# A change to a kernel

A Trainium2 kernel in raw Bass for eight cores. Each change is traced through the code before it is run; then its result is given, and at the end why.

## The inputs

From the reference program:

~~~python
kernel_name = 'mk_cond_resid_d1_seqx_r2_9ccacd'
_drawn_inputs = setup_inputs
def setup_inputs(seed: int=0):
    np.random.seed(seed)
    _w = jnp.asarray
    def _rec_inputs():
        import jax
        import jax.numpy as jnp
        _rk = jax.random.key(seed)
        x = -0.000125 + 0.9999 * jax.random.normal(jax.random.fold_in(_rk, 1), (4, 1024, 512), jnp.float32)
        _lenS = 1024 - jax.random.randint(jax.random.fold_in(_rk, 7), (4,), 0, max(1, 1024 // 4) + 1, jnp.int32)
        _lenS2 = 1024 - jax.random.randint(jax.random.fold_in(_rk, 8), (4,), 0, max(1, 1024 // 4) + 1, jnp.int32)
        cond_1024 = 0.00782532 + 1.00527 * jax.random.normal(jax.random.fold_in(_rk, 11), (4, 512), jnp.float32)
        return (x, cond_1024)
    x, cond_1024 = _rec_inputs()
    def _L0_cond_setup():
        import jax, jax.numpy as jnp
        import numpy as np
        NHID = 512
        NHEAD = 16
        HEAD_DIM = 64
        B, L = (8, 2048)
        key = jax.random.key(seed)
        ks = jax.random.split(key, 12)
        s_in = 1.0 / np.sqrt(NHID)
        s_o = 1.0 / np.sqrt(NHEAD * HEAD_DIM)
        return {'x': jax.random.normal(ks[0], (B, L, NHID), dtype=jnp.float32), 'ax': jax.random.normal(ks[1], (B, NHID), dtype=jnp.float32), 'WQ_w': jax.random.normal(ks[2], (NHID, NHEAD * HEAD_DIM), dtype=jnp.float32) * s_in, 'WQ_b': jnp.zeros((NHEAD * HEAD_DIM,), dtype=jnp.float32), 'WK_w': jax.random.normal(ks[3], (NHID, NHEAD * HEAD_DIM), dtype=jnp.float32) * s_in, 'WK_b': jnp.zeros((NHEAD * HEAD_DIM,), dtype=jnp.float32), 'WV_w': jax.random.normal(ks[4], (NHID, NHEAD * HEAD_DIM), dtype=jnp.float32) * s_in, 'WV_b': jnp.zeros((NHEAD * HEAD_DIM,), dtype=jnp.float32), 'WO_w': jax.random.normal(ks[5], (NHEAD * HEAD_DIM, NHID), dtype=jnp.float32) * s_o, 'WO_b': jnp.zeros((NHID,), dtype=jnp.float32)}
    _L0_cond_all = _L0_cond_setup()
    _L0_cond_in = {k: v for k, v in _L0_cond_all.items() if k in ('WQ_w', 'WQ_b', 'WK_w', 'WK_b', 'WV_w', 'WV_b', 'WO_w', 'WO_b')}
    del _L0_cond_all
    return {'x': x, 'cond_1024': cond_1024, 'L0_cond_WQ_w': _L0_cond_in['WQ_w'], 'L0_cond_WQ_b': _L0_cond_in['WQ_b'], 'L0_cond_WK_w': _L0_cond_in['WK_w'], 'L0_cond_WK_b': _L0_cond_in['WK_b'], 'L0_cond_WV_w': _L0_cond_in['WV_w'], 'L0_cond_WV_b': _L0_cond_in['WV_b'], 'L0_cond_WO_w': _L0_cond_in['WO_w'], 'L0_cond_WO_b': _L0_cond_in['WO_b']}
def setup_inputs(seed=0):
    import zlib
    import numpy as np
    out = dict(_drawn_inputs(seed))
    spreads = {'L0_cond_WQ_b': (0.0, 0.1),
     'L0_cond_WK_b': (0.0, 0.1),
     'L0_cond_WV_b': (0.0, 0.301),
     'L0_cond_WO_b': (0.0, 0.1)}
    factors = {}
    for name, (base, spread) in spreads.items():
        noise = np.random.default_rng([zlib.crc32(name.encode()), seed]).standard_normal(out[name].shape)
        drawn = base * np.exp(spread * noise) if base else spread * noise
        out[name] = jnp.asarray(drawn.astype(out[name].dtype))
    for name, factor in factors.items():
        out[name] = (out[name] * factor).astype(out[name].dtype)
    return out
~~~

## The kernel

This version passes the check below.

~~~python
from contextlib import ExitStack
from itertools import islice
import concourse.bass as bass
from concourse import mybir
F32 = mybir.dt.float32
F32R = mybir.dt.float32r
ALU = mybir.AluOpType
AX = mybir.AxisListType
ACT = mybir.ActivationFunctionType
P = 128
CORES = 8
BATCHES = 4
TOK = 512
HALF = TOK // 2
C = 512
KC = C // P
HEADS = 16
HD = 64
CH = HEADS * HD
NC = CH // P
LANES = P // HEADS
STRIP = 32
GROUPS = P // STRIP
GT = HALF // GROUPS
BANK = 512
TAPS = 3
XCOLS = HALF + 2
XPAD = 264
SCALE = HD ** -0.5
RING = 8
S_SLOTS = 4
V_SLOTS = 4
PAIRS = 3
VALS = 4
TILES = TOK // P
X_PIECES = (KC, 1)
X_DONE = (0, X_PIECES[0])
WARM = 10
WARM_BETWEEN = 2
ITEMS = [(w, c) for c in range(NC) for w in "kq"] + [("v", c) for c in range(NC)]
ITEMS += [("o", c) for c in range(NC)] + [("x", t) for t in range(TILES)]
ORDER = {item: n for n, item in enumerate(ITEMS)}
SPLIT = [i for i in ITEMS if i[0] in "kqo"]
DVE_LOW = [("k", 0), ("q", 0)]
POOL_LOW = [i for i in SPLIT if i not in DVE_LOW]
LAST_COLS = (slice(0, C // 2), slice(C // 2, C))
SUMMED = 7
FIRST_COLLECTS = 1 + NC - SUMMED
POOL_COND = [4, 5, 6, 7]
DVE_COND = [c for c in range(NC) if c not in POOL_COND]
DVE_SUMS = [(1, 0), (1, NC - 1)]
def build(nc, xT, wts, cond_rows, bo_rows, biases_in, tables_in, out):
    with ExitStack() as ctx:
        def sb(name, shape, dt=F32):
            return ctx.enter_context(nc.sbuf_tensor(name, shape, dt))
        def ps(name, shape):
            return ctx.enter_context(nc.psum_tensor(name, shape, F32))
        def sem(name):
            return ctx.enter_context(nc.semaphore(name))
        w_hi = {w: sb(f"w{w}_hi", [P, NC, C], F32R) for w in "kqo"}
        w_lo = {w: sb(f"w{w}_lo", [P, NC, C], F32R) for w in "kqo"}
        raw = sb("raw", [P, RING, C])
        x_raw = sb("x_raw", [P, 2, KC, XPAD])
        x_hi, x_lo = sb("x_hi", [P, 2, KC, XCOLS], F32R), sb("x_lo", [P, 2, KC, XCOLS], F32R)
        keys = sb("keys", [P, NC, TOK + 2])
        first_score_term = sb("first_score_term", [P, TAPS + 1, HALF])
        score_terms_apart = sb("score_terms_apart", [P, S_SLOTS - 2, TAPS, HALF])
        score_term = [first_score_term[:], score_terms_apart[:, 0], score_terms_apart[:, 1],
                      x_raw[:, 0].rearrange("p k n -> p (k n)")[:, 0:TAPS * HALF].rearrange("p (j n) -> p j n", j=TAPS)]
        value_terms_apart = sb("value_terms_apart", [P, V_SLOTS - 1, TAPS, HALF])
        value_term = [value_terms_apart[:, n] for n in range(V_SLOTS - 1)]
        value_term.append(x_raw[:, 1].rearrange("p k n -> p (k n)")[:, 0:TAPS * HALF].rearrange("p (j n) -> p j n", j=TAPS))
        peak = sb("peak", [P, GT])
        expd = sb("expd", [P, TAPS + 1, GT])
        norm = sb("norm", [P, GT])
        whole_alpha = sb("whole_alpha", [P, TAPS, GT])
        group_alpha = sb("group_alpha", [P, TAPS, GT], F32R)
        pair_value = sb("pair_value", [P, PAIRS, HALF])
        value = sb("value", [P, VALS, HALF])
        att0_hi, att0_lo = sb("att0_hi", [P, NC, HALF], F32R), sb("att0_lo", [P, NC, HALF], F32R)
        att_hi = [att0_hi[:], w_hi["k"].rearrange("p c n -> p (c n)")[:, 0:NC * HALF].rearrange("p (c n) -> p c n", c=NC)]
        att_lo = [att0_lo[:], w_lo["k"].rearrange("p c n -> p (c n)")[:, 0:NC * HALF].rearrange("p (c n) -> p c n", c=NC)]
        cond = sb("cond", [P, C])
        biases = sb("biases", [P, 3, NC])
        bq, bk, bv = (biases[:, n, :] for n in range(3))
        tables = sb("tables", [P, STRIP + 1 + P + GROUPS])
        collect = tables[:, 0:STRIP + 1]
        low_rows = collect[:, STRIP:STRIP + 1]
        strip_spread = tables[:, STRIP + 1:STRIP + 1 + P]
        in_strip = tables[:, STRIP + 1 + P:STRIP + 1 + P + GROUPS]
        spread = sb("spread", [P, GROUPS, P], F32R)
        neg_bk = sb("neg_bk", [P, NC])
        neg_cond_key = sb("neg_cond_key", [P, NC])
        cond_key = sb("cond_key", [P, NC])
        cond_value = sb("cond_value", [P, NC])
        cond_value_biased = sb("cond_value_biased", [P, NC])
        key_to_value = sb("key_to_value", [P, NC])
        warm = att0_lo[:, 0, 0:P]
        warm_exp = value[:, 0, 0:1]
        ps_k = [ps(f"ps_k{n}", [P, C]) for n in range(2)]
        ps_q = [ps(f"ps_q{n}", [P, C]) for n in range(2)]
        ps_s = ps("ps_s", [P, 2 * C])
        ps_o0 = [ps(f"ps_o{n}", [P, C]) for n in range(2)]
        ps_o = [ps_o0[0], ps_q[0], ps_k[0], ps_k[1]]
        logits = [ps_o0[h][:, 0:(TAPS + 1) * GT].rearrange("p (j n) -> p j n", j=TAPS + 1) for h in range(2)]
        inverse = [ps_o0[h][:, (TAPS + 1) * GT:(TAPS + 2) * GT] for h in range(2)]
        high_alpha = [ps_o0[h][:, (TAPS + 2) * GT:(2 * TAPS + 2) * GT].rearrange("p (j n) -> p j n", j=TAPS)
                      for h in range(2)]
        cond_row = ps_o0[1][:]
        alpha = ps_s[:, 0:TAPS * HALF].rearrange("p (j n) -> p j n", j=TAPS)
        score_sum = alpha
        raw_in = [sem(f"raw_in{s}") for s in range(RING)]
        x_in = [[sem(f"x_in{h}{n}") for n in range(2)] for h in range(2)]
        small_in = sem("small_in")
        cond_in = sem("cond_in")
        tables_in_sb = sem("tables_in_sb")
        spread_ready = sem("spread_ready")
        stored = sem("stored")
        warm_set = sem("warm_set")
        w_hi_ready = sem("w_hi_ready")
        w_low_dve = sem("w_low_dve")
        w_low_pool = sem("w_low_pool")
        x_hi_ready = sem("x_hi_ready")
        x_low_ready = sem("x_low_ready")
        second_x_low_ready = sem("second_x_low_ready")
        neg_bk_ready = sem("neg_bk_ready")
        neg_cond_ready = sem("neg_cond_ready")
        k_done = sem("k_done")
        q_done = sem("q_done")
        k_ready = sem("k_ready")
        cond_row_ready = sem("cond_row_ready")
        score_term_ready = sem("score_term_ready")
        score_sum_ready = sem("score_sum_ready")
        scores_collected = sem("scores_collected")
        value_term_ready = sem("value_term_ready")
        pair_ready = sem("pair_ready")
        pool_value_ready = sem("pool_value_ready")
        alpha_ready = sem("alpha_ready")
        dve_step = sem("dve_step")
        shifted_ready = sem("shifted_ready")
        exp_ready = sem("exp_ready")
        group_alpha_ready = sem("group_alpha_ready")
        own_value_ready = sem("own_value_ready")
        cond_value_ready = sem("cond_value_ready")
        key_to_value_ready = sem("key_to_value_ready")
        pool_step = sem("pool_step")
        wv_used = sem("wv_used")
        cond_product_ready = sem("cond_product_ready")
        cond_summed = sem("cond_summed")
        att_hi_ready = sem("att_hi_ready")
        att_ready = sem("att_ready")
        resid_ready = sem("resid_ready")
        o_done = sem("o_done")
        out_ready = sem("out_ready")
        block = ctx.enter_context(nc.Block())
        HALVES = [(h, c) for h in range(2) for c in range(NC)]
        SEQ = {hc: n for n, hc in enumerate(HALVES)}
        POOL_SUMS = [hc for hc in HALVES if hc not in DVE_SUMS]
        def value_summed(h, c):
            if (h, c) in DVE_SUMS:
                return own_value_ready, DVE_SUMS.index((h, c)) + 1
            return pool_value_ready, POOL_SUMS.index((h, c)) + 1
        def low_done(item):
            if item in POOL_LOW:
                return w_low_pool, POOL_LOW.index(item) + 1
            return w_low_dve, DVE_LOW.index(item) + 1
        def cond_value_done(c):
            if c in POOL_COND:
                return cond_summed, POOL_COND.index(c) + 1
            return wv_used, DVE_COND.index(c) + 1
        def raw_slot(item):
            n = ORDER[item]
            return raw[:, n % RING, :]
        def raw_arrived(item):
            n = ORDER[item]
            return raw_in[n % RING], 16 * (n // RING + 1)
        def window(c, h):
            first = keys[:, c, h * HALF:(h + 1) * HALF]
            return bass.AP(first.tensor, first.offset, [list(first.ap[0]), [1, TAPS], [1, HALF]])
        def x_piece(h, n):
            return slice(n * KC // X_PIECES[h], (n + 1) * KC // X_PIECES[h])
        def each_tap(row, taps=TAPS):
            return row.unsqueeze(1).to_broadcast([P, taps, row.shape[-1]])
        def group(g):
            return slice(g * GT, (g + 1) * GT)
        @block.sync
        def _(sp):
            def load(item):
                n = ORDER[item]
                if n >= RING:
                    before = ITEMS[n - RING]
                    if before[0] == "v":
                        sp.wait_ge(*cond_value_done(before[1]))
                    else:
                        sp.wait_ge(*low_done(before))
                sp.dma_start(raw_slot(item), wts[item[0]][item[1]]).then_inc(raw_in[n % RING], 16)
            def load_x(h, n):
                k = slice(n * KC // 2, (n + 1) * KC // 2)
                sp.dma_start(x_raw[:, h, k, :], xT[h, n]).then_inc(x_in[h][n], 16)
            load(("k", 0))
            load_x(0, 0)
            load(("q", 0))
            load_x(0, 1)
            sp.wait_ge(x_in[0][0], 16)
            sp.dma_start(biases[:], biases_in).then_inc(small_in, 16)
            for item in ITEMS[2:]:
                load(item)
                if item == ("q", NC - 1):
                    load_x(1, 0)
                    load_x(1, 1)
                if item == ("q", 3):
                    sp.dma_start(tables[:], tables_in).then_inc(tables_in_sb, 16)
                if item == ("q", NC - 2):
                    sp.dma_start(cond[:], cond_rows).then_inc(cond_in, 16)
            for t in range(TILES - 1):
                sp.wait_ge(out_ready, t + 1)
                sp.dma_start(out[t], raw_slot(("x", t))).then_inc(stored, 16)
            for n, cols in enumerate(LAST_COLS):
                sp.wait_ge(out_ready, TILES + n)
                sp.dma_start(out[TILES - 1][:, cols], raw_slot(("x", TILES - 1))[:, cols]).then_inc(stored, 16)
            sp.wait_ge(stored, 16 * (TILES - 1 + len(LAST_COLS)))
        @block.tensor
        def _(pe):
            def three_passes(dst, stat, mov, before=(), ks=range(KC)):
                for a, b in ((0, 0), (0, 1), (1, 0)):
                    for k in ks:
                        for wait in before:
                            if wait[0] == (a, b, k):
                                pe.wait_ge(*wait[1:])
                        mm = pe.matmul(dst, stat[a](k), mov[b](k), start=(a, b, k) == (0, 0, 0),
                                       stop=(a, b, k) == (1, 0, KC - 1))
                return mm
            def warm_up(count):
                for _ in range(count):
                    pe.matmul(ps_o[0][:], warm, warm.unsqueeze(1).to_broadcast([P, C // P, P]), start=True, stop=True)
            def weights(w, c):
                return [lambda k, part=part: part[w][:, c, k * P:(k + 1) * P] for part in (w_hi, w_lo)]
            def tokens(h, cols):
                return [lambda k, part=part: part[:, h, k, cols] for part in (x_hi, x_lo)]
            X_WAITS = [((0, b, k), ready, k + 1) for b, ready in enumerate((x_hi_ready, x_low_ready)) for k in range(KC)]
            def keys_of(h, c, ks=range(KC)):
                n = SEQ[h, c]
                before = []
                if h == 0 and ks[0] == 0:
                    pe.wait_ge(w_hi_ready, SPLIT.index(("k", c)) + 1)
                    before.append(((1, 0, 0), *low_done(("k", c))))
                if n == 0:
                    before += X_WAITS
                if (h, c) == (1, 0):
                    before.append(((0, 1, 0), second_x_low_ready, 1))
                if n >= 2:
                    pe.wait_ge(k_ready, n - 1)
                cols = slice(0, XCOLS) if h == 0 else slice(1, HALF + 1)
                dst = ps_k[n % 2][:, 0:XCOLS if h == 0 else HALF]
                mm = three_passes(dst, weights("k", c), tokens(h, cols), before, ks)
                if ks[-1] == KC - 1:
                    mm.then_inc(k_done, 1)
            def queries_of(h, c, ks=range(KC)):
                n = SEQ[h, c]
                before = []
                if h == 0 and ks[0] == 0:
                    pe.wait_ge(w_hi_ready, SPLIT.index(("q", c)) + 1)
                    before.append(((1, 0, 0), *low_done(("q", c))))
                if n >= 2:
                    pe.wait_ge(score_term_ready, n - 1)
                cols = slice(1, HALF + 1) if h == 0 else slice(0, HALF)
                mm = three_passes(ps_q[n % 2][:, 0:HALF], weights("q", c), tokens(h, cols), before, ks)
                if ks[-1] == KC - 1:
                    mm.then_inc(q_done, 1)
            def collect_scores(h, c):
                n = SEQ[h, c]
                first = c == 0
                if h == 0 and c < SUMMED:
                    pe.wait_ge(tables_in_sb, 16)
                    pe.wait_ge(score_sum_ready, SUMMED - 1)
                    src, first = score_term[0], True
                else:
                    if h == 1 and c == 0:
                        pe.wait_ge(wv_used, len(DVE_COND))
                    pe.wait_ge(score_term_ready, n + 1)
                    src = score_term[n % S_SLOTS]
                taps = TAPS + 1 if first else TAPS
                for g in range(GROUPS):
                    mm = pe.matmul(logits[h][g * STRIP:(g + 1) * STRIP, 0:taps], collect[:, 0:STRIP], src[:, 0:taps, group(g)],
                                   start=first, stop=c == NC - 1)
                mm.then_inc(scores_collected, 1)
            def spread_weights(h):
                if h == 0:
                    pe.wait_ge(spread_ready, GROUPS)
                else:
                    pe.wait_ge(value_term_ready, NC)
                pe.wait_ge(group_alpha_ready, h + 1)
                for g in range(GROUPS):
                    pe.matmul(alpha[:, 0:2, group(g)], spread[:, g, :], group_alpha[:, 0:2, :], start=True, stop=True)
                for g in range(GROUPS):
                    mm = pe.matmul(alpha[:, 2, group(g)], spread[:, g, :], group_alpha[:, 2, :], start=True, stop=True)
                mm.then_inc(alpha_ready, 1)
            def output_of(h, c, t):
                pe.wait_ge(att_hi_ready, SEQ[h, c] + 1)
                if h == 0 and t == 0:
                    pe.wait_ge(w_hi_ready, SPLIT.index(("o", c)) + 1)
                    pe.wait_ge(*low_done(("o", c)))
                dst = ps_o[2 * h + t][:]
                hi, lo = (part[h][:, c, t * P:(t + 1) * P] for part in (att_hi, att_lo))
                pe.matmul(dst, hi, w_hi["o"][:, c, :], start=c == 0, stop=False)
                pe.matmul(dst, hi, w_lo["o"][:, c, :], start=False, stop=False)
                if t == 0:
                    pe.wait_ge(att_ready, SEQ[h, c] + 1)
                mm = pe.matmul(dst, lo, w_hi["o"][:, c, :], start=False, stop=c == NC - 1)
                if c == NC - 1:
                    mm.then_inc(o_done, 1)
            pe.wait_ge(warm_set, 1)
            warm_up(WARM)
            first, second = range(KC // 2), range(KC // 2, KC)
            keys_of(0, 0, first)
            warm_up(WARM_BETWEEN)
            queries_of(0, 0, first)
            keys_of(0, 0, second)
            queries_of(0, 0, second)
            for c in range(1, NC):
                keys_of(0, c)
                queries_of(0, c)
            pe.wait_ge(x_hi_ready, sum(X_PIECES))
            for c in range(NC):
                keys_of(1, c)
                if c == 0:
                    for cc in range(SUMMED - 1, NC):
                        collect_scores(0, cc)
                if c == 4:
                    for cc in range(4):
                        collect_scores(1, cc)
                if c == 7:
                    for cc in range(4, 7):
                        collect_scores(1, cc)
                if c == 2:
                    spread_weights(0)
                queries_of(1, c)
            for c in range(NC):
                output_of(0, c, 0)
                if c == 1:
                    collect_scores(1, NC - 1)
            pe.wait_ge(score_term_ready, 2 * NC)
            output_of(0, 0, 1)
            spread_weights(1)
            for c in range(1, NC - 2):
                output_of(0, c, 1)
            pe.wait_ge(k_ready, 2 * NC)
            fill = {1: NC - 2, 3: NC - 1}
            for c in range(NC - 2):
                output_of(1, c, 0)
                output_of(1, c, 1)
                if c in fill:
                    output_of(0, fill[c], 1)
            for t in range(2):
                for c in range(NC - 2, NC):
                    output_of(1, c, t)
        @block.scalar
        def _(act):
            def weight_high(item):
                w, c = item
                act.wait_ge(*raw_arrived(item))
                act.activation(w_hi[w][:, c, :], raw_slot(item), ACT.Copy).then_inc(w_hi_ready, 1)
            def x_high(h, n):
                k = x_piece(h, n)
                for part in range(2):
                    if k.start <= part * KC // 2 < k.stop:
                        act.wait_ge(x_in[h][part], 16)
                act.activation(x_hi[:, h, k, :], x_raw[:, h, k, 0:XCOLS], ACT.Copy).then_inc(x_hi_ready, 1)
            def keys_out(h, c):
                n = SEQ[h, c]
                act.wait_ge(k_done, n + 1)
                if h == 0:
                    act.activation(neg_cond_key[:, c:c + 1], ps_k[n % 2][:, 0:1], ACT.Copy,
                                   scale=-1.0).then_inc(neg_cond_ready, 1)
                    if c == 0:
                        act.wait_ge(neg_bk_ready, 1)
                    act.activation(keys[:, c, 0:1], ps_k[n % 2][:, 0:1], ACT.Identity, scale=-1.0,
                                   bias=neg_bk[:, c:c + 1])
                    act.wait_ge(neg_cond_ready, c + 1)
                    src, dst = ps_k[n % 2][:, 1:XCOLS], keys[:, c, 1:XCOLS]
                else:
                    src, dst = ps_k[n % 2][:, 0:HALF], keys[:, c, XCOLS:XCOLS + HALF]
                act.activation(dst, src, ACT.Identity, bias=neg_cond_key[:, c:c + 1]).then_inc(k_ready, 1)
            def cond_sum(c):
                act.wait_ge(cond_product_ready, POOL_COND.index(c) + 1)
                act.activation(raw_slot(("v", c)), raw_slot(("v", c)), ACT.Copy,
                               accum_out=cond_value[:, c:c + 1]).then_inc(cond_summed, 1)
            def exp_of(h):
                act.wait_ge(shifted_ready, h + 1)
                act.activation(expd[:], expd[:], ACT.Exp, scale=-SCALE).then_inc(exp_ready, 1)
            def value_high(h, c):
                act.wait_ge(*value_summed(h, c))
                if h == 0 and c == 0:
                    act.wait_ge(cond_value_ready, 1)
                act.activation(att_hi[h][:, c, :], value[:, SEQ[h, c] % VALS, :], ACT.Identity,
                               bias=cond_value_biased[:, c:c + 1]).then_inc(att_hi_ready, 1)
            act.wait_ge(warm_set, 2)
            act.activation(warm_exp, warm_exp, ACT.Exp)
            weight_high(("k", 0))
            ahead = iter(SPLIT[1:])
            x_high(0, 0)
            x_high(0, 1)
            weight_high(next(ahead))
            x_high(0, 2)
            x_high(0, 3)
            for _ in range(2):
                weight_high(next(ahead))
            for c in range(NC):
                keys_out(0, c)
                if c < NC - 2:
                    for _ in range(2):
                        weight_high(next(ahead))
                if c == 4:
                    act.wait_ge(cond_in, 16)
                    act.activation(cond_row, cond[:], ACT.Copy).then_inc(cond_row_ready, 1)
                if c == 5:
                    x_high(1, 0)
            act.wait_ge(tables_in_sb, 16)
            for g in range(GROUPS):
                act.activation(spread[:, g, :], strip_spread, ACT.Copy, scale=in_strip[:, g:g + 1]).then_inc(spread_ready, 1)
            exp_of(0)
            for c in range(NC):
                keys_out(1, c)
                if c == 0:
                    for cc in POOL_COND:
                        cond_sum(cc)
                if c >= 3:
                    value_high(0, c - 3)
                for item in islice(ahead, 2 if c == 0 else 1):
                    weight_high(item)
            value_high(0, 5)
            value_high(0, 6)
            exp_of(1)
            value_high(0, 7)
            for c in range(NC):
                value_high(1, c)
        @block.vector
        def _(dve):
            steps = [0]
            def step(ins):
                steps[0] += 1
                ins.then_inc(dve_step, 1)
                return steps[0]
            def weight_low(item):
                w, c = item
                dve.wait_ge(w_hi_ready, SPLIT.index(item) + 1)
                dve.tensor_tensor(w_lo[w][:, c, :], raw_slot(item), w_hi[w][:, c, :].bitcast(F32),
                                  ALU.subtract).then_inc(w_low_dve, 1)
            def x_low(n):
                k = x_piece(0, n)
                dve.wait_ge(x_hi_ready, n + 1)
                dve.tensor_tensor(x_lo[:, 0, k, :], x_raw[:, 0, k, 0:XCOLS], x_hi[:, 0, k, :].bitcast(F32),
                                  ALU.subtract).then_inc(x_low_ready, 1)
            def score_terms(h, c):
                n = SEQ[h, c]
                dst = score_sum if n == 0 else score_term[n % S_SLOTS][:, 0:TAPS]
                if h == 0 and c >= S_SLOTS + 1:
                    dve.wait_ge(score_sum_ready, c - S_SLOTS)
                if h == 1:
                    dve.wait_ge(scores_collected, FIRST_COLLECTS + max(c - S_SLOTS + 1, 0))
                dve.wait_ge(q_done, n + 1)
                dve.wait_ge(k_ready, n + 1)
                if n == 0:
                    dve.wait_ge(small_in, 16)
                dve.scalar_tensor_tensor(dst, each_tap(ps_q[n % 2][:, 0:HALF]),
                                         bq[:, c:c + 1], window(c, h), ALU.add, ALU.mult).then_inc(score_term_ready, 1)
            def sum_scores(c):
                dve.wait_ge(score_term_ready, c + 1)
                if c > 1:
                    dve.wait_ge(score_sum_ready, c - 1)
                dst = score_term[0][:, 0:TAPS] if c == SUMMED - 1 else score_sum
                dve.tensor_tensor(dst, score_sum, score_term[c % S_SLOTS][:, 0:TAPS],
                                  ALU.add).then_inc(score_sum_ready, 1)
            def value_terms(h, c):
                if c == 0:
                    dve.wait_ge(alpha_ready, h + 1)
                    dve.wait_ge(key_to_value_ready, 1)
                n = SEQ[h, c]
                if n >= V_SLOTS:
                    dve.wait_ge(*value_summed(*HALVES[n - V_SLOTS]))
                dve.scalar_tensor_tensor(value_term[n % V_SLOTS], window(c, h), key_to_value[:, c:c + 1], alpha,
                                         ALU.add, ALU.mult).then_inc(value_term_ready, 1)
            def own_value(h, c):
                dve.wait_ge(value_term_ready, SEQ[h, c] + 1)
                if SEQ[h, c] >= VALS:
                    dve.wait_ge(att_ready, SEQ[h, c] - VALS + 1)
                dve.tensor_reduce(value[:, SEQ[h, c] % VALS, :], value_term[SEQ[h, c] % V_SLOTS].rearrange("p j n -> p n j"), AX.X,
                                  ALU.add).then_inc(own_value_ready, 1)
            def value_low(h, c):
                dve.wait_ge(att_hi_ready, SEQ[h, c] + 1)
                dve.scalar_tensor_tensor(att_lo[h][:, c, :], value[:, SEQ[h, c] % VALS, :],
                                         cond_value_biased[:, c:c + 1], att_hi[h][:, c, :].bitcast(F32),
                                         ALU.add, ALU.subtract).then_inc(att_ready, 1)
            def cond_value_of(c):
                if c == 0:
                    dve.wait_ge(cond_row_ready, 1)
                dve.wait_ge(*raw_arrived(("v", c)))
                dve.scalar_tensor_tensor(raw_slot(("v", c)), raw_slot(("v", c)), 1.0, cond_row, ALU.mult, ALU.mult,
                                         accum_out=cond_value[:, c:c + 1]).then_inc(wv_used, 1)
            def logits_shifted(h):
                dve.wait_ge(scores_collected, FIRST_COLLECTS + h * NC)
                n = step(dve.tensor_reduce(peak[:], logits[h].rearrange("p j n -> p n j"), AX.X, ALU.max))
                dve.wait_ge(dve_step, n)
                dve.scalar_tensor_tensor(expd[:], each_tap(peak[:], TAPS + 1), 0.0, logits[h], ALU.max,
                                         ALU.subtract).then_inc(shifted_ready, 1)
            def softmax_weights(h):
                dve.wait_ge(exp_ready, h + 1)
                n = step(dve.tensor_reduce(norm[:], expd.rearrange("p j n -> p n j"), AX.X, ALU.add))
                dve.wait_ge(dve_step, n)
                n = step(dve.reciprocal(inverse[h], norm[:]))
                dve.wait_ge(dve_step, n)
                dve.tensor_tensor(high_alpha[h].bitcast(F32R), expd[:, 0:TAPS, :], each_tap(inverse[h]), ALU.mult)
                n = step(dve.tensor_tensor(whole_alpha[:], expd[:, 0:TAPS, :], each_tap(inverse[h]), ALU.mult))
                dve.wait_ge(dve_step, n)
                dve.scalar_tensor_tensor(group_alpha[:], whole_alpha[:], low_rows, high_alpha[h], ALU.mult,
                                         ALU.subtract).then_inc(group_alpha_ready, 1)
            def add_residual(t, cols=slice(0, C)):
                dve.wait_ge(o_done, t + 1)
                dve.wait_ge(resid_ready, 16)
                dve.tensor_tensor(raw_slot(("x", t))[:, cols], ps_o[t][:, cols], raw_slot(("x", t))[:, cols],
                                  ALU.add).then_inc(out_ready, 1)
            dve.memset(warm.bitcast(F32), 0.0).then_inc(warm_set, 1)
            dve.memset(warm_exp, 0.0).then_inc(warm_set, 1)
            dve.memset(first_score_term[:, TAPS, :], 0.0).then_inc(warm_set, 1)
            lows = iter(DVE_LOW)
            x_low(0)
            x_low(1)
            for _ in DVE_LOW:
                weight_low(next(lows))
            x_low(2)
            x_low(3)
            dve.wait_ge(small_in, 16)
            dve.tensor_scalar(neg_bk[:], bk, -1.0, None, ALU.mult).then_inc(neg_bk_ready, 1)
            for c in range(NC):
                score_terms(0, c)
                if 1 <= c < SUMMED:
                    sum_scores(c)
                if c in (5, 6):
                    cond_value_of(c - 5)
            cond_value_of(2)
            logits_shifted(0)
            cond_value_of(3)
            softmax_weights(0)
            score_terms(1, 0)
            score_terms(1, 1)
            value_terms(0, 0)
            score_terms(1, 2)
            value_terms(0, 1)
            score_terms(1, 3)
            value_low(0, 0)
            value_terms(0, 2)
            value_low(0, 1)
            value_terms(0, 3)
            for c in range(4, 7):
                score_terms(1, c)
                value_terms(0, c)
                value_low(0, c - 2)
            value_terms(0, 7)
            score_terms(1, 7)
            value_low(0, 5)
            value_low(0, 6)
            logits_shifted(1)
            value_low(0, 7)
            softmax_weights(1)
            value_terms(1, 0)
            value_terms(1, 1)
            own_value(1, 0)
            value_terms(1, 2)
            for c in range(3, NC):
                value_low(1, c - 3)
                value_terms(1, c)
            own_value(1, NC - 1)
            for c in range(NC - 3, NC):
                value_low(1, c)
            add_residual(0)
            add_residual(1)
            add_residual(2)
            for cols in LAST_COLS:
                add_residual(3, cols)
        @block.gpsimd
        def _(pool):
            def weight_low(item):
                w, c = item
                pool.wait_ge(w_hi_ready, SPLIT.index(item) + 1)
                pool.tensor_tensor(w_lo[w][:, c, :], raw_slot(item), w_hi[w][:, c, :].bitcast(F32),
                                   ALU.subtract).then_inc(w_low_pool, 1)
            def second_x_low():
                pool.wait_ge(x_hi_ready, sum(X_PIECES))
                pool.tensor_tensor(x_lo[:, 1], x_raw[:, 1, :, 0:XCOLS], x_hi[:, 1].bitcast(F32),
                                   ALU.subtract).then_inc(second_x_low_ready, 1)
            def cond_product(c):
                pool.wait_ge(*raw_arrived(("v", c)))
                pool.wait_ge(cond_in, 16)
                pool.tensor_tensor(raw_slot(("v", c)), raw_slot(("v", c)), cond[:], ALU.mult).then_inc(cond_product_ready, 1)
            def cond_keys_less_bias():
                pool.wait_ge(small_in, 16)
                pool.wait_ge(neg_cond_ready, NC)
                pool.tensor_tensor(cond_key[:], bk, neg_cond_key[:], ALU.subtract).then_inc(pool_step, 1)
                pool.wait_ge(pool_step, 1)
                pool.tensor_tensor(cond_key[:], cond_key[:], bv, ALU.subtract).then_inc(pool_step, 1)
            def cond_differences():
                pool.wait_ge(wv_used, len(DVE_COND))
                pool.wait_ge(cond_summed, len(POOL_COND))
                pool.wait_ge(pool_step, 2)
                pool.tensor_tensor(key_to_value[:], cond_key[:], cond_value[:], ALU.subtract).then_inc(key_to_value_ready, 1)
                pool.tensor_tensor(cond_value_biased[:], cond_value[:], bv, ALU.add).then_inc(cond_value_ready, 1)
            def pair_taps(h, c):
                n = POOL_SUMS.index((h, c))
                pool.wait_ge(value_term_ready, SEQ[h, c] + 1)
                own = value_term[SEQ[h, c] % V_SLOTS]
                pool.tensor_tensor(pair_value[:, n % PAIRS, :], own[:, 0, :], own[:, 1, :], ALU.add).then_inc(pair_ready, 1)
            def add_value(h, c):
                n, seq = POOL_SUMS.index((h, c)), SEQ[h, c]
                if seq >= VALS:
                    pool.wait_ge(att_ready, seq - VALS + 1)
                pool.wait_ge(pair_ready, n + 1)
                pool.tensor_tensor(value[:, seq % VALS, :], pair_value[:, n % PAIRS, :], value_term[seq % V_SLOTS][:, 2, :],
                                   ALU.add).then_inc(pool_value_ready, 1)
            def add_bias():
                for t in range(TILES):
                    pool.wait_ge(*raw_arrived(("x", t)))
                first = ORDER["x", 0] % RING
                pool.dma_start(raw[:, first:first + TILES, :], bo_rows.unsqueeze(1).to_broadcast([P, TILES, C]),
                               accum_op=ALU.add).then_inc(resid_ready, 16)
            lows = iter(POOL_LOW)
            for _ in range(len(POOL_LOW) - NC):
                weight_low(next(lows))
            second_x_low()
            for c in POOL_COND:
                cond_product(c)
            cond_keys_less_bias()
            cond_differences()
            for c in range(3):
                weight_low(next(lows))
            for h, c in POOL_SUMS:
                pair_taps(h, c)
                add_value(h, c)
                for item in lows:
                    weight_low(item)
                    break
                if (h, c) == (0, NC - 1):
                    add_bias()
def kernel(**inputs):
    import numpy as np
    import concourse.bacc as bacc
    from concourse import mybir as mb
    from concourse.bass_utils import run_bass_kernel_spmd as run
    x = np.asarray(inputs["x"])
    cond = np.asarray(inputs["cond_1024"])
    def by_lane(w):
        return w.reshape(*w.shape[:-1], HEADS, NC, LANES)
    def projection(name):
        w = by_lane(np.asarray(inputs[name]).reshape(KC, P, CH))
        return w.transpose(3, 1, 0, 2, 4).reshape(NC, P, C)
    def by_channel(w):
        return w.reshape(HEADS, NC, LANES, C).transpose(1, 0, 2, 3).reshape(NC, P, C)
    biases = [by_lane(np.asarray(inputs[f"L0_cond_W{w}_b"])).transpose(0, 2, 1).reshape(P, NC) for w in "QKV"]
    to_head = np.kron(np.eye(HEADS), np.ones((LANES, 1))).astype(np.float32)
    common = {
        "wk": projection("L0_cond_WK_w"),
        "wq": projection("L0_cond_WQ_w"),
        "wo": by_channel(np.asarray(inputs["L0_cond_WO_w"])),
        "wv": by_channel(np.asarray(inputs["L0_cond_WV_w"]).T),
        "bo": np.broadcast_to(np.asarray(inputs["L0_cond_WO_b"]), (P, C)),
        "biases": np.stack(biases, axis=1),
        "tables": np.concatenate([to_head, to_head, np.arange(P)[:, None] // HEADS % 2,
                                  np.tile(np.concatenate([-to_head.T, to_head.T]), (GROUPS, 1)),
                                  np.kron(np.eye(GROUPS), np.ones((STRIP, 1)))], axis=1).astype(np.float32),
    }
    in_maps = []
    for core in range(CORES):
        b, odd = divmod(core, CORES // BATCHES)
        row = x[b][::-1] if odd else x[b]
        row = row[:TOK + 1]
        halves = [np.concatenate([cond[b][None], row[:HALF + 1]]), np.concatenate([row[HALF:], row[TOK:]])]
        own = {
            "xT": np.stack([np.pad(part.T.reshape(2, KC // 2, P, XCOLS).transpose(0, 2, 1, 3), [(0, 0)] * 3 + [(0, XPAD - XCOLS)])
                            for part in halves]),
            "x": row[:TOK].reshape(TILES, P, C),
            "cond": np.broadcast_to(cond[b], (P, C)),
        }
        in_maps.append({"in_" + k: np.ascontiguousarray(v) for k, v in {**common, **own}.items()})
    nc = bacc.Bacc("TRN2", target_bir_lowering=False, num_devices=1)
    ap = {k[3:]: nc.dram_tensor(k, v.shape, mb.dt.from_np(v.dtype), kind="ExternalInput").ap()
          for k, v in in_maps[0].items()}
    out = nc.dram_tensor("out", (TILES, P, C), mb.dt.float32, kind="ExternalOutput").ap()
    wide = {"k": ap["wk"], "q": ap["wq"], "o": ap["wo"], "v": ap["wv"], "x": ap["x"]}
    build(nc, ap["xT"], wide, ap["cond"], ap["bo"], ap["biases"], ap["tables"], out)
    got = run(nc, in_maps, core_ids=list(range(CORES)))
    rows = [got.results[core]["out"].reshape(TOK, C) for core in range(CORES)]
    parts = [r[::-1] if core % 2 else r for core, r in enumerate(rows)]
    return np.concatenate(parts).reshape(x.shape)
~~~

## The check

Each version is built for the chip and then run in the instruction-level simulator with its race detector on. The run must end, and the outputs must be finite and agree with the reference within bounds. A version can fail by a data race, a semaphore race, a deadlock, NaN or inf, wrong values, a read of memory that it has not written, or a refusal by the build. The simulator fills memory that was never written with NaN and refuses most reads of bytes that still belong to an earlier tile.

## Change 1, to the kernel above

~~~diff
--- before.py
+++ after.py
@@ -44,6 +44,7 @@
 DVE_LOW = [("k", 0), ("q", 0)]
 POOL_LOW = [i for i in SPLIT if i not in DVE_LOW]
 LAST_COLS = (slice(0, C // 2), slice(C // 2, C))
+LAST_CS = (NC - 2, NC - 1)
 SUMMED = 7
 FIRST_COLLECTS = 1 + NC - SUMMED
 POOL_COND = [4, 5, 6, 7]
@@ -102,13 +103,15 @@
         ps_s = ps("ps_s", [P, 2 * C])
         ps_o0 = [ps(f"ps_o{n}", [P, C]) for n in range(2)]
         ps_o = [ps_o0[0], ps_q[0], ps_k[0], ps_k[1]]
+        last_out = ps_q[1][:, LAST_COLS[0]]
         logits = [ps_o0[h][:, 0:(TAPS + 1) * GT].rearrange("p (j n) -> p j n", j=TAPS + 1) for h in range(2)]
         inverse = [ps_o0[h][:, (TAPS + 1) * GT:(TAPS + 2) * GT] for h in range(2)]
         high_alpha = [ps_o0[h][:, (TAPS + 2) * GT:(2 * TAPS + 2) * GT].rearrange("p (j n) -> p j n", j=TAPS)
                       for h in range(2)]
         cond_row = ps_o0[1][:]
-        alpha = ps_s[:, 0:TAPS * HALF].rearrange("p (j n) -> p j n", j=TAPS)
-        score_sum = alpha
+        alpha = ps_s.rearrange("p (g n) -> p g n", g=GROUPS)[:, :, 0:TAPS * GT]
+        alpha_by_tap = alpha.rearrange("p g (j n) -> p j g n", j=TAPS)
+        score_sum = ps_s[:, 0:TAPS * HALF].rearrange("p (j n) -> p j n", j=TAPS)
         raw_in = [sem(f"raw_in{s}") for s in range(RING)]
         x_in = [[sem(f"x_in{h}{n}") for n in range(2)] for h in range(2)]
         small_in = sem("small_in")
@@ -179,6 +182,9 @@
             return bass.AP(first.tensor, first.offset, [list(first.ap[0]), [1, TAPS], [1, HALF]])
         def x_piece(h, n):
             return slice(n * KC // X_PIECES[h], (n + 1) * KC // X_PIECES[h])
+        def window_by_group(c, h):
+            first = keys[:, c, h * HALF:(h + 1) * HALF]
+            return bass.AP(first.tensor, first.offset, [list(first.ap[0]), [1, TAPS], [GT, GROUPS], [1, GT]])
         def each_tap(row, taps=TAPS):
             return row.unsqueeze(1).to_broadcast([P, taps, row.shape[-1]])
         def group(g):
@@ -291,10 +297,18 @@
                     pe.wait_ge(value_term_ready, NC)
                 pe.wait_ge(group_alpha_ready, h + 1)
                 for g in range(GROUPS):
-                    pe.matmul(alpha[:, 0:2, group(g)], spread[:, g, :], group_alpha[:, 0:2, :], start=True, stop=True)
-                for g in range(GROUPS):
-                    mm = pe.matmul(alpha[:, 2, group(g)], spread[:, g, :], group_alpha[:, 2, :], start=True, stop=True)
+                    mm = pe.matmul(alpha[:, g, :], spread[:, g, :], group_alpha.rearrange("p j n -> p (j n)"), start=True, stop=True)
                 mm.then_inc(alpha_ready, 1)
+            def last_rows_of(c, n):
+                pe.wait_ge(att_ready, SEQ[1, c] + 1)
+                dst = (ps_o[TILES - 1][:, LAST_COLS[0]], last_out)[n]
+                hi, lo = (part[1][:, c, P:2 * P] for part in (att_hi, att_lo))
+                wo_high, wo_low = (part["o"][:, c, LAST_COLS[n]] for part in (w_hi, w_lo))
+                pe.matmul(dst, hi, wo_high, start=n == 1 and c == LAST_CS[0], stop=False)
+                pe.matmul(dst, hi, wo_low, start=False, stop=False)
+                mm = pe.matmul(dst, lo, wo_high, start=False, stop=c == NC - 1)
+                if c == NC - 1:
+                    mm.then_inc(o_done, 1)
             def output_of(h, c, t):
                 pe.wait_ge(att_hi_ready, SEQ[h, c] + 1)
                 if h == 0 and t == 0:
@@ -335,14 +349,16 @@
                 if c == 2:
                     spread_weights(0)
                 queries_of(1, c)
-            for c in range(NC):
+            for c in range(NC - 1):
                 output_of(0, c, 0)
                 if c == 1:
                     collect_scores(1, NC - 1)
             pe.wait_ge(score_term_ready, 2 * NC)
             output_of(0, 0, 1)
+            output_of(0, 1, 1)
             spread_weights(1)
-            for c in range(1, NC - 2):
+            output_of(0, NC - 1, 0)
+            for c in range(2, NC - 2):
                 output_of(0, c, 1)
             pe.wait_ge(k_ready, 2 * NC)
             fill = {1: NC - 2, 3: NC - 1}
@@ -351,9 +367,11 @@
                 output_of(1, c, 1)
                 if c in fill:
                     output_of(0, fill[c], 1)
-            for t in range(2):
-                for c in range(NC - 2, NC):
-                    output_of(1, c, t)
+            for c in LAST_CS:
+                output_of(1, c, 0)
+            for n in range(len(LAST_COLS)):
+                for c in LAST_CS:
+                    last_rows_of(c, n)
         @block.scalar
         def _(act):
             def weight_high(item):
@@ -478,7 +496,8 @@
                 n = SEQ[h, c]
                 if n >= V_SLOTS:
                     dve.wait_ge(*value_summed(*HALVES[n - V_SLOTS]))
-                dve.scalar_tensor_tensor(value_term[n % V_SLOTS], window(c, h), key_to_value[:, c:c + 1], alpha,
+                dve.scalar_tensor_tensor(value_term[n % V_SLOTS].rearrange("p j (g n) -> p j g n", g=GROUPS),
+                                         window_by_group(c, h), key_to_value[:, c:c + 1], alpha_by_tap,
                                          ALU.add, ALU.mult).then_inc(value_term_ready, 1)
             def own_value(h, c):
                 dve.wait_ge(value_term_ready, SEQ[h, c] + 1)
@@ -517,8 +536,12 @@
             def add_residual(t, cols=slice(0, C)):
                 dve.wait_ge(o_done, t + 1)
                 dve.wait_ge(resid_ready, 16)
-                dve.tensor_tensor(raw_slot(("x", t))[:, cols], ps_o[t][:, cols], raw_slot(("x", t))[:, cols],
-                                  ALU.add).then_inc(out_ready, 1)
+                rows = raw_slot(("x", t))[:, cols]
+                return dve.tensor_tensor(rows, ps_o[t][:, cols], rows, ALU.add)
+            def add_last_columns():
+                dve.wait_ge(o_done, TILES + 1)
+                rows = raw_slot(("x", TILES - 1))[:, LAST_COLS[1]]
+                return dve.tensor_tensor(rows, last_out, rows, ALU.add)
             dve.memset(warm.bitcast(F32), 0.0).then_inc(warm_set, 1)
             dve.memset(warm_exp, 0.0).then_inc(warm_set, 1)
             dve.memset(first_score_term[:, TAPS, :], 0.0).then_inc(warm_set, 1)
@@ -558,10 +581,10 @@
             value_terms(0, 7)
             score_terms(1, 7)
             value_low(0, 5)
+            logits_shifted(1)
             value_low(0, 6)
-            logits_shifted(1)
+            softmax_weights(1)
             value_low(0, 7)
-            softmax_weights(1)
             value_terms(1, 0)
             value_terms(1, 1)
             own_value(1, 0)
@@ -572,11 +595,12 @@
             own_value(1, NC - 1)
             for c in range(NC - 3, NC):
                 value_low(1, c)
-            add_residual(0)
-            add_residual(1)
-            add_residual(2)
-            for cols in LAST_COLS:
-                add_residual(3, cols)
+            for t in range(TILES - 1):
+                add_residual(t).then_inc(out_ready, 1)
+            add_residual(TILES - 1, LAST_COLS[0]).then_inc(out_ready, 1)
+            n = step(add_residual(TILES - 1, LAST_COLS[1]))
+            dve.wait_ge(dve_step, n)
+            add_last_columns().then_inc(out_ready, 1)
         @block.gpsimd
         def _(pool):
             def weight_low(item):
~~~

### Trace

1. The hunks in order.
   - `LAST_CS = (6, 7)` is new.
   - `last_out` names `ps_q[1]`, columns 0:256.
   - `alpha` becomes `[P, 4, 192]` over all 1024 columns of `ps_s`. `alpha_by_tap` is its tap-major view, and `score_sum` keeps the old layout.
   - `window_by_group` adds a view of `keys` with three free dims.
   - `spread_weights` goes from eight matmuls to four.
   - `last_rows_of` is new on PE and touches `ps_k[1]`, `ps_q[1]`, `att_ready` and `o_done`.
   - The PE output order moves `output_of(0, 1, 1)` and `output_of(0, 7, 0)`, and replaces the final loop.
   - `value_terms` uses the new views.
   - `add_residual` returns its instruction, and `add_last_columns` is new.
   - In the DVE order, `logits_shifted(1)` and `softmax_weights(1)` each move one `value_low` earlier.
   - The DVE tail now uses `dve_step`.

2. The alpha layout.
   - Group g takes columns 256g to 256g+191: 0–191, 256–447, 512–703 and 768–959.
   - A bank holds 512 fp32, so groups 0 and 1 lie in the first bank of `ps_s` and groups 2 and 3 in the second. No matmul output crosses a bank.
   - The moving operand is `group_alpha` flattened to 3*64 = 192 columns, tap-major, which matches `(j n)` in the output.
   - Does the second `start=True` in a bank spoil the first group? By the Trainium skill's PSUM page it clears status bits over the bank, not data. Each group is one matmul and nothing accumulates, so the data stays.

3. Who still uses `ps_s` under the old layout?
   - `sum_scores(6)` is the last reader of `score_sum` and increments `score_sum_ready` to 6.
   - PE's `collect_scores(0, 6)` waits `pe.wait_ge(score_sum_ready, SUMMED - 1)`, which is 6, before `spread_weights(0)`.
   - `spread_weights(1)` waits `value_term_ready` at 8, after `value_terms(0, 7)`. Both overwrites are ordered.
   - The banks total 2+2+2+2 = 8, and `ps_s` was already two banks, so 768–959 belongs to nobody else.

4. The values read.
   - `alpha_by_tap` at (j, g, n) is column 256g + 64j + n, which PE wrote for tap j, token 64g + n.
   - `window_by_group` at (j, g, n) is `keys` offset h*256 + j + 64g + n. For h=1 the largest is 256+2+192+63 = 513, inside the 514 of a row.
   - The destination is 256j + 64g + n, the order that `own_value` and `pair_taps` read.
   - First trip (0,0) starts at key 0; a middle trip such as (0,4), slot 0, differs only in c; last trip (1,7) uses slot 3, the `x_raw` view, where `(g n)` splits a contiguous row. Values agree.

5. Is the operand legal for `scalar_tensor_tensor`?
   - It takes one PSUM tensor (`alpha_by_tap`) and one SBUF tensor, so the single-PSUM-input rule holds.
   - The destination merges to one run and the keys view to `[1,3],[1,256]`. `alpha_by_tap` has steps 64, 256, 1, which do not merge: three free dims.
   - Earlier uses of this instruction in the kernel have at most two. The Trainium skill gives a three-pattern 3-D layout for `tensor_tensor` and does not say how many dims this instruction's patterns hold. No printed line shows a refusal, so this remains the least certain operand.

6. PE order against `o_done`.
   - `output_of(0, 7, 0)` runs after `spread_weights(1)` and gives 1. `fill[3]` gives `output_of(0, 7, 1)` = 2, then `output_of(1, 7, 0)` = 3. `last_rows_of(7, 0)` gives 4 and `last_rows_of(7, 1)` gives 5.
   - `add_residual(t)` waits t+1 and `add_last_columns` waits 5. The counts match the tiles.
   - Outputs at t=1 skip the low-part wait. (0,1,1) follows (0,1,0), and (0,7,1) follows the moved (0,7,0), so each is covered. The weight waits for ("o", 7) stay inside `output_of(0, 7, 0)`, ahead of (0,7,1).

7. `last_rows_of`.
   - `ps_o[3]` is `ps_k[1]`. c = 0..5 write all 512 columns with start at c=0.
   - n=0 then adds c=6,7 into columns 0:256 with start False, so bits are set and it accumulates.
   - n=1 starts in `ps_q[1]` at c=6 and adds c=7, using `w_hi`/`w_lo` columns 256:512. The total for the right half is `ps_k[1][:, 256:512]` plus `last_out`, and both are added.
   - The wait on `att_ready` at SEQ+1 (15, 16) covers the high part too, since `value_low` waits `att_hi_ready` first.
   - Is `ps_q[1]` still being read by `score_terms(1, 7)`? PE passed `score_term_ready` at 16 long before.

8. Bank collisions at the tail.
   - When DVE reads `ps_k[1]`, `o_done` is 4 and PE writes only `ps_q[1]`.
   - When DVE reads `ps_k[0]` at 3, PE writes `ps_k[1]`. When DVE reads `ps_q[1]`, PE has finished.
   - Columns 256:512 of `ps_k[1]` end without their own stop matmul. The skill says the last flag has no observable effect and that a synchronised read of a partial sum is allowed.

9. The DVE tail.
   - The first add to the right half increments `dve_step` through `step`, and DVE waits that count before `add_last_columns` rereads `rows`. The same-engine read-after-write is fenced.
   - `out_ready` goes 1, 2, 3, 4, 5. SP waits 4 for the left columns and 5 for the right. The left store is disjoint from the right-half writes.

10. Could the moved instructions deadlock?
   - `logits_shifted(1)` needs `scores_collected` at 2+8 = 10. PE issues the last collect after `output_of(0, 1, 0)`, which needs `att_ready` only at 2.
   - `output_of(0, 6, 0)` needs `value_low(0, 6)`, which needs `value_high(0, 6)`. ACT issues that before `exp_of(1)`.
   - `softmax_weights(1)` needs `exp_of(1)`, which needs `shifted_ready` 2, already produced.
   - `value_low(0, 7)` needs `value_high(0, 7)`, after `exp_of(1)`. The pool's `add_value(0, 7)` needs `att_ready` 4. PE needs `att_ready` 8 only after `spread_weights(1)`, whose group weights do not depend on it.
   - `value_terms(1, 0)` needs `alpha_ready` 2, which PE reaches with `att_ready` 7. No cycle.

11. Buffers across the swap.
   - `value_low(0, 6)` between the shift and the softmax touches neither `expd`, `peak` nor `ps_o0[1]`.
   - `group_alpha` is rewritten after DVE has waited `alpha_ready` 1, hence after PE's earlier reads. `own_value(1, 0)` waits `att_ready` 5, already past.

12. Weighing. No race, miscount or wrong index came out. The riskiest new access is the three-free-dim PSUM operand in `value_terms`: its bytes are ordered by `dve.wait_ge(alpha_ready, h + 1)`, and only its encoding is unproven. The forecast is a pass, with a build refusal as the main alternative.

Verdict before the run: it passes the check (chance of passing: 77 in 100).

### Result

The version was refused by the build.

~~~text
AssertionError: scalar_tensor_tensor: in1 lowers to [[1024, 128], [64, 3], [256, 4], [1, 64]], which has 3 free dimensions of more than one element; the compiler back end takes at most two besides the partition dimension (contiguous dimensions merge: slice or rearrange the operand so that they do, or issue one scalar_tensor_tensor per outer index) (the compiler back end: "ScalarTensorTensor instruction requires 2D or 3D inputs")
  line 712, in kernel: build(nc, ap["xT"], wide, ap["cond"], ap["bo"], ap["biases"], ap["tables"], out)
  line 455, in build: @block.vector
  line 569, in _: value_terms(0, 0)
  line 499, in value_terms: dve.scalar_tensor_tensor(value_term[n % V_SLOTS].rearrange("p j (g n) -> p j g n", g=GROUPS),
~~~

## Trying a fix

Step 5 found this operand: `in1` is `alpha_by_tap`, and the message's `[64, 3]`, `[256, 4]`, `[1, 64]` are its taps, groups and tokens, with 128 partitions ahead. The refusal at `value_terms(0, 0)` settles what that step left open; one instruction per tap keeps the new layout.

~~~diff
--- before.py
+++ after.py
@@ -183,7 +183,4 @@
         def x_piece(h, n):
             return slice(n * KC // X_PIECES[h], (n + 1) * KC // X_PIECES[h])
-        def window_by_group(c, h):
-            first = keys[:, c, h * HALF:(h + 1) * HALF]
-            return bass.AP(first.tensor, first.offset, [list(first.ap[0]), [1, TAPS], [GT, GROUPS], [1, GT]])
         def each_tap(row, taps=TAPS):
             return row.unsqueeze(1).to_broadcast([P, taps, row.shape[-1]])
@@ -497,7 +494,11 @@
                 if n >= V_SLOTS:
                     dve.wait_ge(*value_summed(*HALVES[n - V_SLOTS]))
-                dve.scalar_tensor_tensor(value_term[n % V_SLOTS].rearrange("p j (g n) -> p j g n", g=GROUPS),
-                                         window_by_group(c, h), key_to_value[:, c:c + 1], alpha_by_tap,
-                                         ALU.add, ALU.mult).then_inc(value_term_ready, 1)
+                for j in range(TAPS):
+                    first = h * HALF + j
+                    ins = dve.scalar_tensor_tensor(value_term[n % V_SLOTS][:, j, :].rearrange("p (g n) -> p g n", g=GROUPS),
+                                                   keys[:, c, first:first + HALF].rearrange("p (g n) -> p g n", g=GROUPS),
+                                                   key_to_value[:, c:c + 1], alpha_by_tap[:, j, :, :],
+                                                   ALU.add, ALU.mult)
+                ins.then_inc(value_term_ready, 1)
             def own_value(h, c):
                 dve.wait_ge(value_term_ready, SEQ[h, c] + 1)
~~~

Each tap now reads `alpha_by_tap` as `[256, 4], [1, 64]`, two free dimensions, and the other two operands merge to 256 elements. Only the third instruction increments `value_term_ready`, so its counts stay at one per trip; `high_alpha` already relies on a later DVE instruction's increment in the same way. The remaining risk is a fault in the new output tail that the refusal hid, such as the columns of `ps_k[1]` left without a stop. Chance of passing: 85 in 100.

The patched version passed the check.

The run confirms that three calls per trip, reading `alpha_by_tap[:, j, :, :]`, pass the check; the patched version was not run on a chip. The patch cures the fault for the check and keeps the four spread matmuls and the grouped layout. It gives up one instruction per trip of `value_terms`. The other place to mend is the layout: token-major columns `4 * (64g + n) + j` would merge groups and tokens, untested here.

## Why change 1 failed

Two neighbouring free dims merge only where the outer step equals the inner step times the inner count. The groups of `alpha` start 256 columns apart while a tap holds 64 tokens, so tokens and groups stay apart, and so do groups and taps. The limit of two free dims for `scalar_tensor_tensor` stands in the message. Before the change `alpha` was tap-major over `ps_s[:, 0:TAPS * HALF]`, a single contiguous run.

On a chip. The build refuses this version, so no program exists and nothing reaches a chip.

The trace in hindsight. Step 5 went wrong in its weighing. It derived the deciding fact, "`alpha_by_tap` has steps 64, 256, 1, which do not merge: three free dims", and saw that the instruction's earlier uses "have at most two". It then closed on "No printed line shows a refusal", treating the absence of a printed refusal as permission. The precedent in the code called for more doubt, and the message then gave the exact limit for this instruction. Step 12 named the right access but ranked a refusal below a pass.

The layout and the values of steps 2 to 4 hold: the patched version keeps the grouped `alpha` and passes.

To carry over. When a change reorders a buffer's layout and reads it through a permuted view, merge the dims of every operand of each `scalar_tensor_tensor` by hand: more than two free dims of more than one element left is a build refusal.
